# A change to a kernel

A Trainium2 kernel in raw Bass. Each change is traced through the code before it is run; then its result is given, and at the end why.

## The inputs

The reference program's inputs, by name, type and shape:

~~~text
x: float32 [3125, 256]
src: int32 [50000]
dst: int32 [50000]
L0_gnn_weight: float32 [256, 256]
L0_gnn_bias: float32 [256]
L1_gnn_W_conv: float32 [256, 128]
L1_gnn_b_conv: float32 [128]
L1_gnn_W_lin: float32 [128, 64]
L1_gnn_b_lin: float32 [64]
L1_gnn_W_dec1: float32 [64, 128]
L1_gnn_b_dec1: float32 [128]
L1_gnn_W_dec2: float32 [128, 256]
L1_gnn_b_dec2: float32 [256]
L2_gnn_W1: float32 [256, 256]
L2_gnn_b1: float32 [256]
L2_gnn_W2: float32 [256, 256]
L2_gnn_b2: float32 [256]
L2_gnn_a: float32 [1]
L3_gnn_W_gc: float32 [256, 256]
L3_gnn_b_gc: float32 [256]
L3_gnn_W_res: float32 [256, 256]
L3_gnn_b_res: float32 [256]
L3_gnn_Wg: float32 [256, 64]
L3_gnn_bg: float32 [64]
L3_gnn_w1: float32 [64, 256, 512]
L3_gnn_b1: float32 [64, 512]
L3_gnn_w2: float32 [64, 512, 256]
L3_gnn_b2: float32 [64, 256]
L3_gnn_gamma: float32 [256]
L3_gnn_beta: float32 [256]
~~~

## The kernel

This version passes the check below. Parts that the changes do not touch are left out, as marked.

~~~python
from contextlib import ExitStack
import concourse.bass as bass
from concourse import mybir
ALU = mybir.AluOpType
ACT = mybir.ActivationFunctionType
AX = mybir.AxisListType
F32 = mybir.dt.float32
F32R = mybir.dt.float32r
BF16 = mybir.dt.bfloat16
F16 = mybir.dt.float16
I32 = mybir.dt.int32
U32 = mybir.dt.uint32
U8 = mybir.dt.uint8
P = 128
# ... lines 15 to 25 left out
    def tile(self, i):
        assert self.n in (0, self.per_tile), (self.n, self.per_tile)
        self.base, self.n = self.past + i * self.per_tile, 0
    def done(self, ins):
        self.n += 1
        ins.then_inc(self.sem, 1)
        self.eng.wait_ge(self.sem, self.base + self.n)
def gnn_program(nc, A, out):
    x, src, dst = A["x"], A["src"], A["dst"]
    N, F = x.shape
    E = src.shape[0]
    T = (N + P - 1) // P
    NP = T * P
    LAST = N - (T - 1) * P
    EC = (E + P - 1) // P
    EG = (EC + P - 1) // P
    HC = A["L1_gnn_W_conv"].shape[1]
    HL = A["L1_gnn_W_lin"].shape[1]
    NE, _, H = A["L3_gnn_w1"].shape
    HT = H // P
    KF = F // P
    PARTS = 2
# ... lines 48 to 53 stand in the diff
    UNROLL, PAIR = 4, 2
    TURN = 9
    TURNS = -(-T // TURN)
    SPLIT = 5
    CUT = (T + 1) // 2 * P
    ROUND = 3
    TURNED = P + 2
    ROUNDS = -(-T // ROUND)
    MAXCH = TOP * N // P + NE
    MAXCH = -(-MAXCH // RING) * RING
    ZROWS = -(-(MAXCH + RING) // (T - 3))
    NCH = MAXCH + RING
    PART_BITS = 16
    PART = (1 << PART_BITS) // RING + 1
    assert all(n * PART >> PART_BITS == n // RING and n * PART < 1 << 24 for n in range(MAXCH + RING))
    YROWS = -(-TOP * NP // (P * (T - 3)))
    TRASH = NCH * P
    assert FIELDS * FW >= N and FW == 4 * 87 and FW + 1 < BANK and T % 2 == 1 and T % SPLIT == 0 and NCH <= P and F == 256 and HC == P
    a_fwd = nc.dram_tensor("counts_src_on_rows", (T, P, T * P), F32, kind="Internal").ap()
    a_rev = nc.dram_tensor("counts_dst_on_rows", (T, P, T, P), F32, kind="Internal").ap()
    a_fwd2 = nc.dram_tensor("rests_src_on_rows", (T, P, T * P), F32, kind="Internal").ap()
    a_rev2 = nc.dram_tensor("rests_dst_on_rows", (T, P, T, P), F32, kind="Internal").ap()
# ... lines 76 to 78 left out
    with ExitStack() as ctx:
# ... lines 80 to 82 left out
        def S(name):
            if name not in sems:
                sems[name] = ctx.enter_context(nc.semaphore(name))
            return sems[name]
# ... lines 87 to 89 left out
        identF = sb("identF", [P, P])
# ... lines 91 to 96 left out
        wcv = sb("wcv", [P, KF, HC])
        wln = sb("wln", [P, HL])
        wd1 = sb("wd1", [HL, HC])
# ... lines 100 to 107 left out
        col = {k: sb("col_" + k, [P, 1]) for k in ("conv", "lin", "dec1", "a")}
        col_h1 = sb("col_h1", [P, KF])
        wlnT = sb("wlnT", [HL, P])
        wld = sb("wld", [P, HC])
# ... lines 112 to 189 left out
        words = [None, None]
        for n in range(2):
            words[n], at = view(xsb, at, FW + 2, I32)
# ... lines 193 to 277 left out
        psum = ctx.enter_context(nc.psum_tensor("psum", [P, 8, BANK], F32))
# ... lines 279 to 291 left out
            return [hi > t for _, hi in COMBINED].index(True)
        PHASES = ["load", "table"]
        def digit(m):
            return digits[:, m, :].bitcast(U8).rearrange("p (c b) -> p b c", b=4)[:, 0:BYTES, :]
        def fields_of(rows, m):
            return rows[:, 0:FIELDS * FW].rearrange("p (b m c) -> p b m c", m=FIELDS // BYTES, c=FW)[:, :, m, :]
        def of_field(v, n):
            return v[:, n * FW:(n + 1) * FW]
        def turned_tiles(b_par, r):
            s = 2 + 3 * ((TURNS * b_par + r) % 2)
            return s, range(r * TURN, min(T, (r + 1) * TURN))
        def groups_of(e, b):
            v = e.value_load(tab[0:1, bass.ds(b, 1)], min_val=0, max_val=(1 << 30) - 1)
            more = (v >> 9) & 127
            start = e.snap(e.to_reg((v >> 16) * UNROLL), min_val=0, max_val=1 << 15)
            middle = e.snap(e.to_reg(start + (more >> 1) * (2 * UNROLL)), min_val=0, max_val=1 << 15)
            upto = e.snap(e.to_reg(start + more * UNROLL + UNROLL), min_val=0, max_val=1 << 15)
            return e.snap(e.to_reg((v & 511) - start), min_val=-(1 << 15), max_val=511), start, middle, upto
        def next_groups(e, b, start):
            v = e.value_load(tab[0:1, bass.ds(b, 1)], min_val=0, max_val=(1 << 30) - 1)
            more = e.snap(e.to_reg((v >> 7) & 508), min_val=0, max_val=508)
            middle = e.snap(e.to_reg((more & 504) + start), min_val=0, max_val=1 << 15)
# ... lines 314 to 320 stand in the diff
        def heavy_join(e, n):
            e.drain().then_inc(S("heavy_joined"), 1)
            e.wait_ge(S("heavy_joined"), 5 * n)
        SIGNALS = {
            "scaled": ["l0", "h2b"], "part0": ["split", "l0", "l1", "h1a", "h1b", "h2a", "h2b"],
            "summed": ["l0", "l1", "h1a", "h1b", "h2a", "h2b", "l3"],
            "g_turned": ["l0", "l1", "h1b", "l3"], "pre": ["l0", "l1", "l3"], "x_turned": ["l0", "l3"],
            "proj": ["l0", "h1b"], "inner": ["l1", "h1b"], "inner_read": ["l1", "h1b"],
            "normed": ["l0", "l1", "h2b"], "negative": ["l0"], "exped": ["l0"], "active": ["h1b"],
            "x4_made": ["l3"], "x4_turned": ["l3"], "x4T": ["l3"], "logits": ["l3"],
            "x4_kept": ["l3"], "top": ["l3"]}
        SIGNALS["part1"] = SIGNALS["part0"]
        SIGNALS["sum_read"] = SIGNALS["low"] = SIGNALS["summed"]
        SIGNALS["gT"], SIGNALS["xT"] = SIGNALS["g_turned"], SIGNALS["x_turned"]
        SIGNALS["moments"] = SIGNALS["eps"] = SIGNALS["rstd"] = SIGNALS["x_kept"] = SIGNALS["normed"]
        def past(ph, name):
            return T * SIGNALS[name].index(ph)
        def block_of(ph, par):
            return (SIGNALS["summed"].index(ph) + par) % 2
        def block_loads(ph, i, par):
            return 8 * (past(ph, "summed") + i - block_of(ph, par)) + 16
# ... lines 342 to 344 left out
        def nothing(i, par):
            pass
        def tiles(e, body):
            pipeline(e, [(0, body)])
        def pipeline(e, stages, whole=None, unrolled=False):
            depth = max(lag for lag, _ in stages)
            def turn(it, par, known):
                todo = [(lambda f=f, lag=lag: f(it(lag), (par + lag) % 2)) for lag, f in stages
                        if not known or 0 <= it(lag) < T]
                if whole is None:
                    for f in todo:
                        f()
                else:
                    whole(it, par, todo, known)
            pairs = 0 if unrolled else (T - depth) // 2
            for n in range(depth):
                turn(lambda lag, n=n: n - lag, n % 2, True)
            if pairs:
                with e.Fori(0, pairs) as j:
                    for u in range(2):
                        turn(lambda lag, u=u: 2 * j + (depth + u - lag), (depth + u) % 2, False)
            for n in range(depth + 2 * pairs, T + depth):
                turn(lambda lag, n=n: n - lag, n % 2, True)
        def load_biases(e):
# ... lines 369 to 372 left out
            lot += [(bgb[:, :], A["L3_gnn_bg"].rearrange("(a f) -> a f", a=1).to_broadcast([P, NE])),
                    (col["conv"][:, :], A["L1_gnn_b_conv"].rearrange("(p a) -> p a", a=1)),
                    (col["lin"][0:HL, :], A["L1_gnn_b_lin"].rearrange("(p a) -> p a", a=1)),
                    (col["dec1"][:, :], A["L1_gnn_b_dec1"].rearrange("(p a) -> p a", a=1)),
                    (col_h1[:, 0:1], A["L2_gnn_b1"][0:P].rearrange("(p a) -> p a", a=1)),
                    (col_h1[:, 1:2], A["L2_gnn_b1"][P:2 * P].rearrange("(p a) -> p a", a=1)),
                    (col["a"][:, :], A["L2_gnn_a"].rearrange("(p a) -> p a", a=1).to_broadcast([P, 1]))]
# ... lines 380 to 462 left out
        def pe_moe(e):
            for h in range(HT):
                mm = e.transpose(psum[:, 5, h * NE:(h + 1) * NE], b1rows[:, h * P:(h + 1) * P], identF[0:NE, 0:NE])
            mm.then_inc(S("b1_turned"), 1)
            e.wait_ge(S("chunk_experts"), 1)
            e.transpose(psum[0:1, 6, 0:P], ecol[:, 0:1], identF[:, :]).then_inc(S("chunk_experts_up"), 1)
# ... lines 469 to 471 left out
            def turn(j, n):
                e.wait_ge(S(f"rows_in{n}"), 16 * j + 16)
                for k in range(KF):
                    mm = e.transpose(turned[n][:, k * P:(k + 1) * P], xin[n][:, k * P:(k + 1) * P], identF[:, :])
# ... lines 476 to 497 left out
            def chunks(j, ends=False, starts=False):
                for n in range(RING):
# ... lines 500 to 507 left out
                    if n == 0 and starts:
                        e.wait_ge(S("inputs_loaded"), 16 * (LOADS + 2))
                        for a in range(2):
                            mm = e.transpose(pids[a], pick_rows[0:NCH, :, a], identF[0:NCH, 0:NCH])
# ... lines 512 to 526 left out
        def act_moe(e):
            e.wait_ge(S("b1_turned"), 1)
            e.activation(b1T[:, :, :].rearrange("p h x -> p (h x)"), psum[:, 5, 0:HT * NE], ACT.Copy)\
# ... lines 530 to 533 left out
            def gelu(c, n):
                ex = e.value_load(etab[0:1, bass.ds(c, 1)], min_val=0, max_val=NE - 1)
                e.wait_ge(S("hidden_summed"), c + 1)
                for h in range(HT):
                    mm = e.activation(hTs[n][:, h, :], summed[n][:, h * P:(h + 1) * P], ACT.Gelu,
                                      bias=b1T[:, h, bass.ds(ex, 1)])
# ... lines 540 to 556 left out
            for g, (lo, hi) in enumerate(OUT):
                e.wait_ge(S("out_shift"), g + 1)
                for t in range(lo, hi):
                    e.activation(X4[:, t, :], X4[:, t, :], ACT.Identity, scale=out_r[:, t:t + 1], bias=out_shift[:, t:t + 1])\
                        .then_inc(S("out_made"), 1)
        def dve_moe(e, st):
# ... lines 563 to 565 left out
            st.done(e.tensor_scalar(eint[0:1, 0:1], pages[0:1, 0:1], -1.0, float(PART), ALU.add, ALU.mult))
# ... lines 567 to 610 left out
            for g, (lo, hi) in enumerate(COMBINED):
                e.tensor_tensor(X4[:, lo:hi, :], X4[:, lo:hi, :], G[:, :].unsqueeze(1).to_broadcast([P, hi - lo, F]), ALU.subtract)\
# ... lines 613 to 622 left out
            diagonal = identF[:, :].unsqueeze(1).to_broadcast(halves)
# ... lines 624 to 677 left out
        def _(e):
# ... lines 679 to 690 left out
                load(r[k:k + 1, EG - 1, 0:E - full * P], a[full * P:E].rearrange("(c e) -> c e", c=1))
            e.wait_ge(ld, n[0])
            e.sem_inc(S("edges_loaded"), 1)
            e.wait_ge(S("pads_set"), 3)
            phase_end(e, "load")
            load(X[:, 0:T - 1, :], x[0:(T - 1) * P, :].rearrange("(t p) f -> p t f", p=P))
            load(X[0:LAST, T - 1, :], x[(T - 1) * P:N, :])
            for w, k in ((wl0, "L0_gnn_weight"), (wcv, "L1_gnn_W_conv"), (wh1, "L2_gnn_W1"), (wh2, "L2_gnn_W2"),
                         (wgc, "L3_gnn_W_gc"), (wrs, "L3_gnn_W_res"), (wgt, "L3_gnn_Wg")):
                load(w[:, :, :], A[k].rearrange("(k p) f -> p k f", p=P))
            for w, k in ((wln, "L1_gnn_W_lin"), (wd1, "L1_gnn_W_dec1"), (wd2, "L1_gnn_W_dec2")):
                load(w[:, :], A[k])
            load(b1rows[:, :], A["L3_gnn_b1"])
            n[0] += 16 * load_biases(None)
            def zero_rows(buf, c, n):
                e.dma_start(buf[bass.ds(c * P, n * P), :].rearrange("(p k) f -> p k f", p=P),
                            zrow[:, :].bitcast(F32).unsqueeze(1).to_broadcast([P, n, F]))\
                    .then_inc(S("rows_zeroed"), 16)
            phase_end(e, "table")
            e.dma_start(ids[0:NCH * P, :].rearrange("(p c) a -> p (c a)", p=P), G[:, 0:2 * NCH])\
                .then_inc(ld, 16)
# ... lines 712 to 718 stand in the diff
            def store_rows(i, par):
                if isinstance(i, int) and i == T - 2:
                    first_block()
                e.wait_ge(S("lower_cast"), 2 * (i + 1))
                e.wait_ge(S("upper_cast"), i + 1)
                e.dma_start(a_rev[bass.ds(band_of(i, par), 1), :, :, :].rearrange("a p s c -> p (a s c)"),
                            band_rows[par][:, :].bitcast(F32))\
                    .then_inc(S(f"rows_stored_{par}"), 16)
            def store_cols(i, par):
# ... lines 728 to 734 stand in the diff
                    e.wait_ge(S(f"cols_stored_{par}"), 16 * (T // 2 + 1 - par))
            e.wait_ge(S("heavy_known"), 1)
            is_heavy = e.value_load(heavy[0:1, 0:1], min_val=0, max_val=1)
            with e.If(is_heavy > 0):
                counts_stored()
                for h in range(2):
                    e.wait_ge(S(f"block_in0{h}"), 16)
                heavy_join(e, 1)
                with e.Fori(0, T) as b:
                    e.wait_ge(S("rest_turned"), 2 * ROUNDS * (b + 1))
                    band = e.value_load(order[0:1, bass.ds(b, 1)], min_val=0, max_val=T - 1)
                    for n, (rev, fwd) in enumerate(((a_rev, a_fwd), (a_rev2, a_fwd2))):
                        e.dma_start(rev[bass.ds(band, 1), :, :, :].rearrange("a p s c -> p (a s c)"),
                                    band_rows[n][:, :].bitcast(F32))\
                            .then_inc(S("rest_stored"), 16)
                        e.dma_start(fwd[bass.ds(band, 1), :, :].rearrange("a p c -> p (a c)"), band_cols[n][:, :].bitcast(F32))\
                            .then_inc(S("rest_stored"), 16)
                e.wait_ge(S("rest_stored"), 64 * T)
                e.dma_start(blk[0][:, :].bitcast(F32), a_fwd[0:1, :, :].rearrange("a p c -> p (a c)"))\
                    .then_inc(S("block_again"), 16)
                e.wait_ge(S("block_again"), 16)
# ... lines 756 to 801 left out
        def _(e):
# ... lines 803 to 805 left out
            for g in range(EG):
                e.transpose(psum[:, 0, g * P:(g + 1) * P], src_rows[:, g * P:(g + 1) * P], identF[:, :])
                mm = e.transpose(psum[:, 1, g * P:(g + 1) * P], dst_rows[:, g * P:(g + 1) * P], identF[:, :])
            mm.then_inc(S("edges_turned"), 1)
            e.wait_ge(S("chunk_ends"), 2)
            for g in range(EG):
                e.matmul(psum[0:32, 2, g * P:(g + 1) * P], chunk_lo[:, g * 32:(g + 1) * 32], identF[:, :],
                         start=True, stop=True)
                mm = e.matmul(psum[0:32, 3, g * P:(g + 1) * P], chunk_hi[:, g * 32:(g + 1) * 32], identF[:, :],
# ... lines 815 to 817 left out
            for k in range(2):
                mm = e.transpose(psum[0:1, 4, k * 32:(k + 1) * 32], bandcol[0:32, k:k + 1], identF[0:32, 0:32])
# ... lines 820 to 850 left out
                        s, tiles_ = turned_tiles(par, r)
                        for k, t in enumerate(tiles_):
                            o = k % 3 * TURNED
                            mm = e.matmul(psum[:, s + k // 3, o:o + TURNED], band_rows[par][:, t * P:(t + 1) * P],
                                          identR[:, :], start=True, stop=True)
                        mm.then_inc(S("band_transposed"), 1)
                return do
            ends_of = [groups_of(e, 0), None]
            def band(it, par, side, known):
                b = it(0)
                first, middle, last = side if side else (lambda: None,) * 3
                def amid():
                    middle()
                    if b + 1 < T:
                        ends_of[1 - par] = next_groups(e, b + 1, ends_of[par][3])
                first()
                if b < T:
                    chunks(b, par, ends_of[par], amid)
                else:
                    middle()
                last()
# ... lines 872 to 881 stand in the diff
                heavy_join(e, 1)
                with e.Fori(0, T) as b:
                    _, before, _, upto = groups_of(e, b)
                    e.wait_ge(S("rest_turned"), 2 * ROUNDS * b)
                    e.wait_ge(S("rest_degrees"), b)
                    for q in range(NB):
                        w = min(BANK, NP - q * BANK)
                        e.matmul(psum[:, q, 0:w], zrow[:, 0:P], zrow[:, 0:w], start=True, stop=True)
                    with e.Fori(before, upto) as k:
                        e.wait_ge(S("wide_ready"), (FIELDS + 1) * (k + 1))
                        for q in range(NB):
                            w = min(BANK, FIELDS * FW - q * BANK)
                            mm = e.matmul(psum[:, q, 0:w], one_d[:, 0, :], wide_s[:, q * BANK:q * BANK + w],
                                          start=False, stop=True, skip_group_check=True)
                        mm.then_inc(S("wide_used"), 1)
                    e.matmul(psum[:, 7, 0:2 * T], zrow[:, 0:P], zrow[:, 0:2 * T], start=True, stop=True)\
                        .then_inc(S("wide_summed"), 1)
                    e.wait_ge(S("plane1_made"), b + 1)
                    for n in range(2):
                        for r in range(ROUNDS):
                            e.wait_ge(S("rest_turned"), 2 * ROUNDS * b + ROUNDS * n + r)
# ... lines 903 to 941 left out
                        mm.then_inc(S("half_used"), 1)
                    m = k - lo
                    if gap and m % gap == gap - 1 and m // gap < len(side) and k < hi - 1:
                        side[m // gap]()
                if hi == T:
                    if own:
                        mm = e.matmul(o, identR[:, 0:P],
                                      XS[:, bass.ds(i, 1), :, 0:Fw].rearrange("p a s f -> p (a s) f"),
                                      start=False, stop=True, skip_group_check=True)
                    mm.then_inc(S("tile_summed"), 1)
            def sides(spec, it, par):
                return [(lambda f=f, lag=lag: f(it(lag), (par + lag) % 2)) for lag, f in spec[4]
                        if not isinstance(it(0), int) or 0 <= it(lag) < T]
            def last_known(spec):
                return T - READY[spec[0]]
            def sums(specs):
                for q, spec in enumerate(specs):
                    ph = spec[0]
                    depth = max([lag for lag, _ in spec[4]] or [0])
                    after = specs[q + 1] if q + 1 < len(specs) else None
                    before = specs[q - 1][0] if q else "split"
                    def of(n):
                        return sides(spec, lambda lag: n - lag, n % 2)
# ... lines 965 to 971 stand in the diff
                        add(spec, None, 2, 0, of(1) + of(2))
                    first = max(3, depth)
                    for n in range(3, first):
                        full(n)
                    pairs = 0 if ph == "l3" else (T - first) // 2
                    if pairs:
                        with e.Fori(0, pairs) as j:
                            for u in range(2):
                                par = (first + u) % 2
                                add(spec, None, 2 * j + (first + u), par,
                                    sides(spec, lambda lag, u=u: 2 * j + (first + u - lag), par))
                    for n in range(first + 2 * pairs, T):
                        full(n)
                    if after is None:
                        for n in range(T, T + depth):
                            for f in of(n):
                                f()
                        continue
                    known = last_known(spec)
                    fill = [(i, k) for i in range(2) for k in range(known)]
                    cut_at = [len(fill) * u // (depth + 1) for u in range(depth + 2)]
                    for u in range(depth + 1):
# ... lines 994 to 1004 left out
            def turn(ph, need, sig, o, a, nt):
                def step(i, par):
                    e.wait_ge(S("tile_" + need), past(ph, need) + i + 1)
                    v = a[par] if isinstance(a, list) else a
                    for k in range(nt):
                        mm = e.transpose(o[:, k * P:(k + 1) * P], v[:, k * P:(k + 1) * P], identF[:, :])
# ... lines 1011 to 1036 left out
            def own_turned(i, par):
                e.wait_ge(S("tile_x_kept"), past("h2b", "x_kept") + i + 1)
                for k in range(KF):
                    mm = e.transpose(pT2[:, k * P:(k + 1) * P],
                                     X[:, i, k * P:(k + 1) * P], identF[:, :])
# ... lines 1042 to 1049 left out
            sums([("l0", XSa, F, False, [
# ... lines 1051 to 1053 left out
                (3, dense("l0", ["xT"], "proj", [o[:, 0:HC] for o in pD2], two(tT2, wcv)))]),
                  ("l1", XSb, HC, True, [
                (2, dense("l1", ["inner_read"], "pre", pD[0], [(tT[:, 1, :], wd2[:, :])])),
                (1, turn("l1", "sum_read", "g_turned", pT, G, 1)),
                (1, dense("l1", ["gT"], "inner", pdec, [(wld[:, :], tT[:, 0, :])]))]),
# ... lines 1059 to 1074 left out
        def _(e):
# ... lines 1076 to 1079 left out
            def read_words(b, par):
# ... lines 1081 to 1084 left out
                e.activation(words[par][:, 0:FW + 1], psum[:, par, 0:FW + 1], ACT.Copy)\
                    .then_inc(S("words_read"), 1)
            def out_rounds(lo, hi):
                def do(b, par):
                    if lo == 0:
                        e.wait_ge(S(f"cols_stored_{par}"), 8 * (b - par))
                    for r in range(lo, hi):
                        e.wait_ge(S("band_transposed"), TURNS * b + r + 1)
                        s, tiles_ = turned_tiles(par, r)
                        full = len(tiles_) // 3
                        for at, banks, n in ((0, full, 3), (full, 1, len(tiles_) % 3)):
                            if n == 0:
                                continue
                            turned = psum[:, s + at:s + at + banks, 0:n * TURNED].rearrange("p g (t c) -> p g t c", c=TURNED)
                            t0 = r * TURN + 3 * at
                            e.activation(outdeg_by[:, bass.ds(b, 1), t0:t0 + n * banks]
                                         .rearrange("p a (g t) -> p (a g) t", t=n), turned[:, :, :, P], ACT.Copy)
                            last = e.activation(band_cols[par][:, t0 * P:(t0 + n * banks) * P]
                                                .rearrange("p (g t c) -> p g t c", t=n, c=P), turned[:, :, :, 0:P], ACT.Copy)
                        last.then_inc(S("band_turned"), 1)
                return do
            def cast_upper(b, par):
                if not (isinstance(b, int) and b < 2):
                    e.wait_ge(S("band_transposed"), TURNS * (b - 1))
                e.wait_ge(S(f"rows_stored_{par}"), 8 * (b - par))
# ... lines 1110 to 1122 stand in the diff
                heavy_join(e, 1)
                with e.Fori(0, T) as b:
                    e.wait_ge(S("rest_stored"), 64 * b)
                    e.wait_ge(S("wide_summed"), b + 1)
                    e.activation(band_rows[0][:, :], psf[:, 0:NP], ACT.Copy).then_inc(S("plane0_made"), 1)
                    for n in range(2):
                        for r in range(ROUNDS):
                            w = min(T, (r + 1) * ROUND) - r * ROUND
                            e.wait_ge(S("rest_transposed"), 2 * ROUNDS * b + ROUNDS * n + r + 1)
                            e.activation(band_cols[n][:, r * ROUND * P:(r * ROUND + w) * P]
                                         .rearrange("p (t c) -> p t c", c=P),
                                         psum[:, 0, 0:w * TURNED].rearrange("p (t c) -> p t c", c=TURNED)[:, :, 0:P],
                                         ACT.Copy).then_inc(S("rest_turned"), 1)
                    e.activation(outdeg_by[:, bass.ds(b, 1), :].rearrange("p a t -> p (a t)"),
                                 psum[:, 7, 0:2 * T].rearrange("p (t two) -> p t two", two=2)[:, :, 0],
                                 ACT.Copy).then_inc(S("rest_degrees"), 1)
                heavy_join(e, 2)
                heavy_join(e, 3)
            def pick(v, par):
                return v[par] if isinstance(v, list) else v
            def split_a(ph, need, a, XS, w):
                def do(i, par):
                    e.wait_ge(S("tile_" + need), past(ph, need) + i + 1)
                    e.activation(XS[:, bass.ds(i, 1), 0, 0:w].rearrange("p a f -> p (a f)"), pick(a, par), ACT.Copy)\
                        .then_inc(S("tile_part0"), 1)
                return do
            def low(ph, w, scale):
                def do(i, par):
                    e.wait_ge(S("tile_summed"), past(ph, "summed") + i + 1)
                    e.wait_ge(S("tile_sum_read"), past(ph, "sum_read") + i)
                    e.activation(Lo[:, 0:w], agg[block_of(ph, par)][:, w:2 * w], ACT.Copy, scale=scale[:, bass.ds(i, 1)])\
                        .then_inc(S("tile_low"), 1)
                return 1, do
            def copy(ph, need, sig, o, a, func=ACT.Copy, **kw):
                def do(i, par):
                    e.wait_ge(S("tile_" + need), past(ph, need) + i + 1)
                    e.activation(o, pick(a, par), func, **kw).then_inc(S("tile_" + sig), 1)
                return do
            def run(ph, stages):
                pipeline(e, stages, unrolled=True)
            def flat(t):
                return t[:, :, :].rearrange("p k c -> p (k c)")
            for t in range(T):
                if t % SPLIT == 0:
# ... lines 1167 to 1175 stand in the diff
                       (4, split_a("l0", "scaled", V2[:, 0:HC], XSb, HC))])
            run("l1", [low("l1", HC, dis),
                       (1, copy("l1", "g_turned", "gT", tT[:, 0, :], pT[:, 0:P], ACT.Relu, bias=col["conv"][:, :])),
                       (1, copy("l1", "inner", "inner_read", tT[:, 1, :], pdec, ACT.Relu, bias=col["dec1"][:, :])),
                       (2, split_a("l1", "normed", Xn, XSa, F))])
            run("h1a", [low("h1a", F, binv), (1, split_a("h1a", "sum_read", G[:, :], XSb, F))])
            def biased(i, par):
                e.wait_ge(S("tile_inner"), past("h1b", "inner") + i + 1)
                for h in range(KF):
                    mm = e.activation(V[:, h * P:(h + 1) * P], pT2[:, h * P:(h + 1) * P], ACT.Identity, bias=col_h1[:, h:h + 1])
                mm.then_inc(S("tile_inner_read"), 1)
            run("h1b", [low("h1b", F, dinv), (2, split_a("h1b", "proj", pD2, XSa, F)),
                        (1, copy("h1b", "g_turned", "gT", flat(tT), pT)), (1, biased)])
            run("h2a", [low("h2a", F, binv), (1, split_a("h2a", "sum_read", G[:, :], XSb, F))])
            run("h2b", [low("h2b", F, dinv), (2, split_a("h2b", "scaled", G2[:, :], XSa, F))])
            def gap_exp(i, par):
                e.wait_ge(S("picks_made"), i + 1)
                if i:
                    e.wait_ge(S("gates_made"), 3 * i)
                e.activation(exps[:, 0:1], top_val[:, i, 0:1], ACT.Exp, scale=-1.0, bias=top_val[:, i, 1:2])\
                    .then_inc(S("gap_exped"), 1)
            run("l3", [low("l3", F, ndst), (2, gap_exp), (1, copy("l3", "x_turned", "xT", flat(tT2), pT2)),
                       (1, copy("l3", "g_turned", "gT", flat(tT), pT)),
                       (1, copy("l3", "x4_turned", "x4T", flat(tT3), px4))])
            act_moe(e)
        @block.vector
        def _(e):
            st = Steps(e, S("dve_setup"))
            e.memset(zrow[:, :].bitcast(U32), 0).then_inc(S("pads_set"), 1)
            st.done(e.memset(src_rows_i, FAR))
            st.done(e.memset(dst_rows_i, FAR))
            e.sem_inc(S("pads_set"), 1)
            st.done(e.memset(X[:, T - 1, :], 0.0))
            e.sem_inc(S("pads_set"), 1)
            e.memset(mhalf[:, :], -0.5)
            e.memset(ones[:, :], 1.0)
            e.memset(onesB[:, :], 1.0)
            e.memset(identR[:, P:P + 1].bitcast(F32), 1.0)
            e.memset(identR[:, P + 1:TURNED].bitcast(F32), 0.0)
            for n in range(2):
                e.memset(band_rows[n][:, FIELDS * FW:NP].bitcast(F32), 0.0)
# ... lines 1217 to 1227 stand in the diff
            e.wait_ge(S("edges_loaded"), 1)
            e.tensor_copy(src_rows, src_rows_i).then_inc(S("rows_float"), 1)
            e.tensor_copy(dst_rows, dst_rows_i).then_inc(S("rows_float"), 1)
            e.wait_ge(S("rows_float"), 2)
            phase_end(e, "load")
            ends = scr1[:, 0:2 * EG]
            d3 = dst_rows.rearrange("c (g e) -> c g e", g=EG)
            st.done(e.tensor_reduce(ends[:, 0:EG], d3, AX.X, ALU.min))
            st.done(e.tensor_reduce(ends[:, EG:2 * EG], d3, AX.X, ALU.max))
            e.tensor_copy(chunk_lo.rearrange("p (g b) -> p g b", g=EG),
                          ends[:, 0:EG].unsqueeze(2).to_broadcast([P, EG, 32])).then_inc(S("chunk_ends"), 1)
            e.tensor_copy(chunk_hi.rearrange("p (g b) -> p g b", g=EG),
                          ends[:, EG:2 * EG].unsqueeze(2).to_broadcast([P, EG, 32])).then_inc(S("chunk_ends"), 1)
            e.wait_ge(S("edges_turned"), 1)
            st.done(e.tensor_copy(srccol, psum[:, 0, 0:EG * P]))
            st.done(e.tensor_copy(icol, srccol))
            st.done(e.tensor_scalar(icol, icol, 2, None, ALU.arith_shift_right))
            st.done(e.tensor_scalar(icol, icol, 754.0, None, ALU.mult))
            st.done(e.tensor_scalar(icol, icol, 16, None, ALU.arith_shift_right))
            st.done(e.tensor_copy(fcol, icol))
            st.done(e.scalar_tensor_tensor(scol, fcol, float(-FW), srccol, ALU.mult, ALU.add))
            st.done(e.tensor_scalar(icol, icol, 11.0, None, ALU.mult))
            st.done(e.tensor_scalar(icol, icol, 5, None, ALU.arith_shift_right))
            st.done(e.scalar_tensor_tensor(icol, fcol, 3.0, icol, ALU.mult, ALU.subtract))
# ... lines 1252 to 1254 left out
            st.done(e.tensor_scalar(pairs_d, dcol.unsqueeze(2).to_broadcast([P, EG * P, 2]), float(-(NP // 2)), None, ALU.add))
# ... lines 1256 to 1260 left out
            st.done(e.scalar_tensor_tensor(in_band[B, :], psum[B, 3, :], bandcol[B, 2:3], in_band[B, :],
                                           ALU.is_ge, ALU.mult))
            BIG = float(EG * P)
# ... lines 1264 to 1267 left out
            e.tensor_scalar(bandcol[B, 0:1], bandcol[B, 4:5], BIG, float(EC - 1), ALU.add, ALU.min)\
# ... lines 1269 to 1276 left out
            st.done(e.tensor_tensor(scr1[0:1, 0:32], br[:, 32:64], br[:, 0:32], ALU.subtract))
            groups = words[0][0:1, 0:32]
            st.done(e.tensor_scalar(groups, scr1[0:1, 0:32], float(UNROLL - 1), None, ALU.add))
# ... lines 1280 to 1284 left out
            st.done(e.tensor_tensor(br[:, 32:64], br[:, 64:96], scr1[0:1, 0:32], ALU.subtract))
# ... lines 1286 to 1315 left out
            def wide(b, k, chunk, by):
                for u in range(by):
                    c = chunk(u)
                    e.wait_ge(S("wide_used"), k + u)
                    e.tensor_scalar(one_d[:, 0, :], nodes[:, bass.ds(b * P, P)], float(NP // 2), dcol[:, bass.ds(c, 1)],
                                    ALU.add, ALU.is_equal).then_inc(S("wide_ready"), 1)
                    for n in range(FIELDS):
                        e.tensor_scalar(of_field(wide_s, n), iota_f, float(n * FW), srccol[:, bass.ds(c, 1)],
# ... lines 1324 to 1327 left out
            def cut(b, par):
# ... lines 1329 to 1332 left out
                for m, mask in enumerate(MASKS):
                    e.tensor_scalar(digits[:, m, :], words[par][:, 0:FW], mask, 3 * m, ALU.bitwise_and,
# ... lines 1335 to 1340 left out
            pipeline(e, [(0, first_half), (1, cut), (0, next_ends), (0, second_half), (2, nothing)], unrolled=True)
# ... lines 1342 to 1365 left out
            with e.If(is_heavy > 0):
                heavy_join(e, 1)
                with e.Fori(0, T) as b:
                    chunk_loop(e.value_load(order[0:1, bass.ds(b, 1)], min_val=0, max_val=T - 1), wide, groups_of(e, b), 1, 3, UNROLL)
                    e.wait_ge(S("plane0_made"), b + 1)
                    e.tensor_tensor(band_rows[1][:, :], psum[:, :, :].rearrange("p b c -> p (b c)")[:, 0:NP],
                                    band_rows[0][:, :].bitcast(F32), ALU.subtract).then_inc(S("plane1_made"), 1)
# ... lines 1373 to 1378 left out
            st.done(e.scalar_tensor_tensor(dinv[:, :], outdeg[:, :], 0.5, dinv[:, :], ALU.is_ge, ALU.mult))
            st.done(e.scalar_tensor_tensor(binv[:, :], indeg[:, :], 0.5, binv[:, :], ALU.is_ge, ALU.mult))
# ... lines 1381 to 1384 left out
            def split_v(ph, a, XS, w, i):
                e.wait_ge(S("tile_part0"), past(ph, "part0") + i + 1)
                e.tensor_tensor(XS[:, bass.ds(i, 1), 1, 0:w].rearrange("p a f -> p (a f)"), a,
                                XS[:, bass.ds(i, 1), 0, 0:w].rearrange("p a f -> p (a f)").bitcast(F32),
                                ALU.subtract).then_inc(S("tile_part1"), 1)
# ... lines 1390 to 1401 left out
            def norm(ph, i, a, o):
# ... lines 1403 to 1405 left out
                e.tensor_scalar(o, a, mv[:, 0:1], rstd[:, 0:1], ALU.subtract, ALU.mult)\
                    .then_inc(S("tile_normed"), 1)
                e.wait_ge(S("tile_normed"), past(ph, "normed") + i + 1)
            def prelu(st, o, a, tmp):
                st.done(e.tensor_scalar(tmp, a, 0.0, col["a"][:, 0:1], ALU.min, ALU.mult))
                return e.scalar_tensor_tensor(o, a, 0.0, tmp, ALU.max, ALU.add)
            for t in range(T):
# ... lines 1413 to 1415 left out
                e.scalar_tensor_tensor(XSa[:, t, 1, :], X[:, t, :], nsrc[:, t:t + 1], XSa[:, t, 0, :].bitcast(F32),
                                       ALU.mult, ALU.subtract).then_inc(S("tile_part1"), 1)
            e.wait_ge(S("norms_ready"), T // SPLIT + 2)
            def run(ph, stages):
                pipeline(e, stages, unrolled=True)
# ... lines 1421 to 1432 left out
            def l0_split(i, par):
                e.wait_ge(S("tile_proj"), past("l0", "proj") + i + 1)
                e.wait_ge(S("tile_part1"), past("l0", "part1") + i)
                e.tensor_scalar(V2[:, 0:HC], pD2[par][:, 0:HC], tcol(dis, i), None, ALU.mult)\
                    .then_inc(S("tile_scaled"), 1)
                e.wait_ge(S("tile_scaled"), past("l0", "scaled") + i + 1)
                split_v("l0", V2[:, 0:HC], XSb, HC, i)
            run("l0", [(1, l0_sum), (2, l0_norm), (4, l0_split)])
            st1 = Steps(e, S("tile_steps"), 3, 4 * T)
            def l1_sum(i, par):
                read_sum("l1", i, par, HC, dis)
# ... lines 1444 to 1496 left out
            e.memset(rooms[:, 0, :], float(P))
            e.memset(rooms[:, 1, :], float(CAP))
            e.memset(pages, float(NE))
            e.memset(page_rows, float(P))
            st.done(e.tensor_scalar(ends_at, iota_e[:, :], float(P), float(P), ALU.mult, ALU.add))
            st.done(e.tensor_scalar(page_expert, iota_e[:, :], pcol[:, 0:1], None, ALU.is_equal))
            st.done(e.tensor_scalar(page_end, pcol[:, 0:1], float(P), float(P), ALU.mult, ALU.add))
# ... lines 1504 to 1539 left out
            def l3_slots(i, par):
# ... lines 1541 to 1547 left out
                st5.done(e.tensor_tensor(past_room, rank.unsqueeze(1).to_broadcast(pair), rooms, ALU.is_ge))
                e.tensor_tensor(rows_of, rank, room, ALU.subtract).then_inc(S("ranks_read"), 1)
                st5.done(e.tensor_tensor(new, taken, room, ALU.is_gt))
                st5.done(e.tensor_tensor_scan(so_far, ones[:, 0:NE], new, 0.0, ALU.mult, ALU.add))
                st5.done(e.tensor_scalar(new_end, so_far, pages[:, 0:1], float(P), ALU.add, ALU.mult))
                st5.done(e.tensor_tensor(further, new_end, ends_at, ALU.subtract))
                st5.done(e.scalar_tensor_tensor(past_room[:, 0, :], further, float(-P), past_room[:, 0, :], ALU.add, ALU.mult))
# ... lines 1555 to 1567 left out
            pipeline(e, [(2, l3_top), (1, l3_sum), (2, l3_slots), (1, l3_x4)], unrolled=True)
            dve_moe(e, st)
        @block.gpsimd
        def _(e):
            e.memset(identF[:, :], 0.0).then_inc(S("ident_set"), 1)
            e.wait_ge(S("ident_set"), 1)
            e.affine_select(out=identF[:, :], in_=identF[:, :], compare_op=ALU.not_equal, fill=1.0, base=0,
# ... lines 1575 to 1592 left out
            e.affine_select(out=vmask[:, :], in_=vmask[:, :], compare_op=ALU.is_ge, fill=0.0, base=LAST - 1,
                            pattern=[[0, P]], channel_multiplier=-1).then_inc(S("masks_set"), 1)
            e.affine_select(out=valid[:, :], in_=valid[:, :], compare_op=ALU.is_ge, fill=0.0, base=N - 1,
# ... lines 1596 to 1603 left out
            e.iota(rows_free[:, :, 0], [[1, P]], base=TOP * NP, channel_multiplier=NCH,
                   allow_small_or_imprecise_dtypes=True).then_inc(S("masks_set"), 1)
            e.memset(rows_free[:, :, 1], 0.0).then_inc(S("masks_set"), 1)
            e.memset(minus[:, :], -1.0).then_inc(S("masks_set"), 1)
            e.iota(pcol[:, :], [[0, 1]], base=0, channel_multiplier=1, allow_small_or_imprecise_dtypes=True)\
                .then_inc(S("masks_set"), 1)
            e.wait_ge(S("iotas_set"), 5)
            e.wait_ge(S("masks_set"), 13)
            phase_end(e, "load")
            phase_end(e, "table")
            e.sem_inc(S("onehots_used"), UNROLL)
            e.sem_inc(S("band_turned"), 1)
            def cast(b, par):
                e.wait_ge(S("words_read"), b + 1)
                carry_wait(e)
                e.tensor_copy(indeg[:, bass.ds(band_of(b, par), 1)], words[par][:, FW:FW + 1]).then_inc(S("degree_kept"), 1)
                if not (isinstance(b, int) and b < 2):
                    e.wait_ge(S("band_transposed"), TURNS * (b - 1))
                e.wait_ge(S(f"rows_stored_{par}"), 8 * (b - par))
                carry_wait(e)
                for m in range(2):
# ... lines 1625 to 1631 stand in the diff
                e.tensor_tensor(nsrc[:, b], nsrc[:, b], mhalf[:, b], ALU.pow).then_inc(S("norms_ready"), 1)
            e.wait_ge(S("degrees_read"), 2)
            for n in (ndst, dis):
                e.tensor_tensor(n[:, :], n[:, :], mhalf[:, :], ALU.pow).then_inc(S("norms_ready"), 1)
            e.wait_ge(S("heavy_known"), 1)
            is_heavy = e.value_load(heavy[0:1, 0:1], min_val=0, max_val=1)
            with e.If(is_heavy > 0):
                heavy_join(e, 1)
                heavy_join(e, 2)
                e.wait_ge(S("degrees_again"), 3)
                e.tensor_tensor(nsrc[:, :], nsrc[:, :], mhalf[:, :], ALU.pow).then_inc(S("norms_again"), 1)
                e.wait_ge(S("norms_again"), 1)
                heavy_join(e, 3)
            e.wait_ge(S("norms_ready"), T // SPLIT + 2)
            def norm_tile(ph, lag):
                def body(i, par):
                    e.wait_ge(S("tile_moments"), past(ph, "moments") + i + 1)
                    carry_wait(e)
                    e.tensor_scalar(ve[:, :], mv[:, 1:2], EPS, None, ALU.add).then_inc(S("tile_eps"), 1)
                    e.wait_ge(S("tile_eps"), past(ph, "eps") + i + 1)
                    e.tensor_tensor(rstd[:, :], ve[:, :], mhalf[:, 0:1], ALU.pow).then_inc(S("tile_rstd"), 1)
                    e.wait_ge(S("tile_normed"), past(ph, "normed") + i + 1)
                    e.tensor_copy(X[:, bass.ds(i, 1), :].rearrange("p a f -> p (a f)"), Xn[par])\
                        .then_inc(S("tile_x_kept"), 1)
                pipeline(e, [(lag, body)], unrolled=True)
# ... lines 1657 to 1684 left out
            def l3_pages(i, par):
# ... lines 1686 to 1688 left out
                e.tensor_tensor(rooms, rooms, taken.unsqueeze(1).to_broadcast([P, TOP, NE]), ALU.subtract).then_inc(done, 1)
# ... lines 1690 to 1703 left out
            pipeline(e, [(2, l3_gates), (2, l3_first), (1, l3_keep), (2, l3_scatter), (2, l3_last), (2, l3_ids)], unrolled=True)
# ... lines 1705 to 1724 left out
~~~

## The check

Each version is built for the chip and then run in the instruction-level simulator with its race detector on. The run must end, and the outputs must be finite and agree with the reference within bounds. A version can fail by a data race, a semaphore race, a deadlock, NaN or inf, wrong values, a read of memory that it has not written, or a refusal by the build. The simulator fills memory that was never written with NaN and refuses most reads of bytes that still belong to an earlier tile.

## Change 1, to the kernel above

~~~diff
--- before.py
+++ after.py
@@ -48,6 +48,7 @@
     BANK = 512
     NB = (NP + BANK - 1) // BANK
     TPB = BANK // P
+    SHIFT = T // 2 - 2
     FIELDS, BYTES = 9, 3
     MASKS = (0x070707, 0x383838, 0xC0C0C0)
     FW = 348
@@ -314,7 +315,7 @@
             upto = e.snap(e.to_reg(start + UNROLL + more), min_val=0, max_val=1 << 15)
             return e.snap(e.to_reg((v & 511) - start), min_val=-(1 << 15), max_val=511), start, middle, upto
         def band_of(i, par):
-            return i >> 1 if par == 0 else T - 1 - (i >> 1)
+            return T - 1 - (i >> 1) if par == 0 else ((i >> 1) + SHIFT) % (T // 2)
         def phase_end(e, name):
             e.drain().then_inc(S("phases_ended"), 1)
             e.wait_ge(S("phases_ended"), 5 * (PHASES.index(name) + 1))
@@ -712,7 +713,7 @@
             assert n[0] == 16 * LOADS
             e.wait_ge(ld, 16 * (LOADS + 1))
             def first_block():
-                e.wait_ge(S("cols_stored_0"), 16)
+                e.wait_ge(S("cols_stored_1"), 16 * (T // 2 - SHIFT + 1))
                 for h, (lo, hi) in enumerate(HALVES):
                     e.dma_start(blk[0][:, lo:hi].bitcast(F32), a_fwd[0:1, :, lo:hi].rearrange("a p c -> p (a c)"))\
                         .then_inc(S(f"block_in0{h}"), 16)
@@ -728,7 +729,7 @@
                 e.wait_ge(S("band_turned"), TURNS * (i + 1) + 1)
                 e.dma_start(a_fwd[bass.ds(band_of(i, par), 1), :, :].rearrange("a p c -> p (a c)"), band_cols[par][:, :].bitcast(F32))\
                     .then_inc(S(f"cols_stored_{par}"), 16)
-            pipeline(e, [(1, store_rows), (2, store_cols)])
+            pipeline(e, [(1, store_rows), (2, store_cols)], unrolled=True)
             def counts_stored():
                 for par in range(2):
                     e.wait_ge(S(f"rows_stored_{par}"), 16 * (T // 2 + 1 - par))
@@ -872,10 +873,6 @@
             pipeline(e, [(2, turn_rounds(0, 1)), (2, turn_rounds(1, TURNS)), (2, nothing)], band, unrolled=True)
             e.wait_ge(S("degrees_summed"), 1)
             e.matmul(psum[:, 0, 0:2], ones[:, :], totals[:, :], start=True, stop=True).then_inc(S("edges_summed"), 1)
-            e.transpose(psum[0:HL, 4, 0:P], wln[:, :], identF[:, :]).then_inc(S("dec_turned"), 1)
-            e.wait_ge(S("dec_joined"), 1)
-            e.matmul(psum[:, 4, P:P + HC], wlnT[:, :], wd1[:, :], start=True, stop=True)
-            e.matmul(psum[:, 4, P + HC:P + HC + 1], wd1[:, :], col["lin"][0:HL, :], start=True, stop=True).then_inc(S("dec_turned"), 1)
             e.wait_ge(S("heavy_known"), 1)
             is_heavy = e.value_load(heavy[0:1, 0:1], min_val=0, max_val=1)
             with e.If(is_heavy > 0):
@@ -965,7 +962,12 @@
                     def full(n):
                         add(spec, before if n == 0 else None, n, n % 2, of(n))
                     if q == 0:
+                        e.transpose(psum[0:HL, 4, 0:P], wln[:, :], identF[:, :]).then_inc(S("dec_turned"), 1)
                         full(0)
+                        e.wait_ge(S("dec_joined"), 1)
+                        e.matmul(psum[:, 4, P:P + HC], wlnT[:, :], wd1[:, :], start=True, stop=True)
+                        e.matmul(psum[:, 4, P + HC:P + HC + 1], wd1[:, :], col["lin"][0:HL, :], start=True, stop=True)\
+                            .then_inc(S("dec_turned"), 1)
                         full(1)
                         full(2)
                     else:
@@ -1110,13 +1112,6 @@
                 e.wait_ge(S("digits_cut"), len(MASKS) * (b + 1))
                 e.activation(fields_of(band_rows[par], 2), digit(2), ACT.Copy).then_inc(S("upper_cast"), 1)
             pipeline(e, [(1, read_words), (2, out_rounds(0, 2)), (1, cast_upper), (2, out_rounds(2, TURNS)), (3, nothing)])
-            e.wait_ge(S("dec_turned"), 1)
-            e.activation(wlnT[:, :], psum[0:HL, 4, 0:P], ACT.Copy).then_inc(S("dec_joined"), 1)
-            e.wait_ge(S("dec_turned"), 2)
-            e.activation(wld[:, :], psum[:, 4, P:P + HC], ACT.Copy).then_inc(S("dec_joined"), 1)
-            e.activation(col["dec1"][:, :], psum[:, 4, P + HC:P + HC + 1], ACT.Identity, bias=col["dec1"][:, :])\
-                .then_inc(S("dec_joined"), 1)
-            e.wait_ge(S("dec_joined"), 3)
             e.wait_ge(S("heavy_known"), 1)
             is_heavy = e.value_load(heavy[0:1, 0:1], min_val=0, max_val=1)
             with e.If(is_heavy > 0):
@@ -1167,9 +1162,16 @@
                     e.wait_ge(S("norms_ready"), t // SPLIT + 1)
                 e.activation(XSa[:, t, 0, :], X[:, t, :], ACT.Copy, scale=nsrc[:, t:t + 1])\
                     .then_inc(S("tile_part0"), 1)
+            e.wait_ge(S("dec_turned"), 1)
+            e.activation(wlnT[:, :], psum[0:HL, 4, 0:P], ACT.Copy).then_inc(S("dec_joined"), 1)
             e.wait_ge(S("norms_ready"), T // SPLIT + 2)
             for par in range(2):
                 e.wait_ge(S(f"rows_stored_{par}"), 16 * (T // 2 + 1 - par))
+            e.wait_ge(S("dec_turned"), 2)
+            e.activation(wld[:, :], psum[:, 4, P:P + HC], ACT.Copy).then_inc(S("dec_joined"), 1)
+            e.activation(col["dec1"][:, :], psum[:, 4, P + HC:P + HC + 1], ACT.Identity, bias=col["dec1"][:, :])\
+                .then_inc(S("dec_joined"), 1)
+            e.wait_ge(S("dec_joined"), 3)
             run("l0", [low("l0", F, ndst), (1, copy("l0", "g_turned", "gT", flat(tT), pT)),
                        (3, copy("l0", "x_turned", "xT", flat(tT2), pT2)),
                        (2, copy("l0", "negative", "exped", G2[:, :], U[:, :], ACT.Exp)),
@@ -1217,11 +1219,14 @@
             e.wait_ge(S("ident_set"), 2)
             st.done(e.tensor_copy(identR[:, 0:P], identF[:, :]))
             e.wait_ge(S("iotas_set"), 5)
-            halves_i, odd_i, back_i = [words[0][0:32, k * 33:(k + 1) * 33] for k in range(3)]
+            halves_i, odd_i, back_i, wrap_i = [words[0][0:32, k * 33:(k + 1) * 33] for k in range(4)]
             st.done(e.tensor_scalar(halves_i, order[:, :], 1, None, ALU.arith_shift_right))
             st.done(e.tensor_scalar(odd_i, order[:, :], 1, None, ALU.bitwise_and))
             st.done(e.tensor_scalar(back_i, halves_i, -2.0, float(T - 1), ALU.mult, ALU.add))
-            st.done(e.tensor_tensor(back_i, back_i, odd_i, ALU.mult))
+            st.done(e.tensor_scalar(wrap_i, halves_i, float(T // 2 - SHIFT), float(-(T // 2)), ALU.is_ge, ALU.mult))
+            st.done(e.tensor_tensor(wrap_i, wrap_i, back_i, ALU.subtract))
+            st.done(e.scalar_tensor_tensor(wrap_i, wrap_i, float(SHIFT), odd_i, ALU.add, ALU.mult))
+            st.done(e.tensor_tensor(back_i, back_i, wrap_i, ALU.add))
             st.done(e.tensor_tensor(order[:, :], back_i, halves_i, ALU.add))
             st.done(e.tensor_scalar(bandcol[0:32, 2:3], order[:, 32:33], float(P), None, ALU.mult))
             st.done(e.tensor_scalar(bandcol[0:32, 3:4], order[:, 32:33], float(P), float(P - 1), ALU.mult, ALU.add))
@@ -1625,7 +1630,7 @@
                     e.wait_ge(S("digits_cut"), len(MASKS) * b + m + 1)
                     carry_wait(e)
                     e.tensor_copy(fields_of(band_rows[par], m), digit(m)).then_inc(S("lower_cast"), 1)
-            pipeline(e, [(1, cast), (3, nothing)])
+            pipeline(e, [(1, cast), (3, nothing)], unrolled=True)
             e.wait_ge(S("degrees_read"), 1)
             for g in range(T // SPLIT):
                 b = slice(g * SPLIT, (g + 1) * SPLIT)
~~~

### Trace

1. The diff, hunk by hunk:
 - `SHIFT = T // 2 - 2` is new.
 - `band_of` changes its map. It feeds the indices of `a_rev`, `a_fwd` and `indeg`.
 - `first_block` waits on `cols_stored_1` instead of `cols_stored_0`.
 - The sync store pipeline becomes unrolled.
 - The PE's decoder transpose and two matmuls (bank 4, `dec_turned`) move from before the heavy test into `sums`, around `full(0)`.
 - ACT's three copies (`wlnT`, `wld`, `col["dec1"]`, with `dec_joined`) move past the heavy branch and the split loop.
 - DVE computes `order` with a fourth slice, `wrap_i`.
 - The gpsimd `cast` pipeline becomes unrolled.

2. Constants. T is odd and a multiple of 5, `FIELDS * FW` = 3132 is at least N, and `band_rows[n][:, FIELDS * FW:NP]` is written. These fit T = 25: NP = 3200, T//2 = 12, SHIFT = 10, TURNS = 3.

3. Is `band_of` still a permutation? Even i: 0→24, 2→23, 12→18, 24→12. Odd i: 1→10, 3→11, 5→0, 7→1, 23→(11+10)%12 = 9. The evens cover 12..24 and the odds 0..11. Every band is written once.

4. Does `order` agree with it? halves = b>>1 and back = 24-2·halves.
 - Even b: the multiply by `odd_i` zeroes `wrap_i`, so order = 24-halves: b=0 gives 24, b=24 gives 12.
 - b=1: wrap = 0-24 = -24, then +10 = -14; back = 24-14 = 10; order = 10.
 - b=5: halves 2, is_ge 2 gives -12, back 20, wrap -32, then -22; back -2; order 0.
 - b=23: halves 11, wrap -12-2 = -14, then -4; back -2; order 9.
 All match. Entries past T stay non-negative: b=25 gives 10, b=31 gives 13. Small integers are exact in VectorE's fp32 arithmetic.

5. Is `wrap_i` legal and written before it is read? It occupies columns 99..131 of `words[0]`, which is FW+2 = 350 wide. Its first instruction writes it from `halves_i`. Each step is in `st.done`, which increments and waits, so same-engine read-after-write is covered. All operands start at partition 0 in SBUF. The list has four slices for four names.

6. Could the register form of `band_of` meet `%`? Both changed callers, sync and gpsimd, now receive Python integers. In ACT's looped pipeline, `out_rounds` indexes `outdeg_by` by b, and `cast_upper` does not use `band_of`. Part of `read_words` is left out. Its printed copy goes to `words[par]`, not to a band index.

7. Does unrolling sync change order or miss `first_block`? Depth is 2. Turn n runs `store_rows(n-1)` and `store_cols(n-2)`. `i == T - 2` = 23 arrives once, at n=24, as it did in the looped form's tail, where pairs = 11. The gpsimd `cast` runs b=0..24 with the same waits: b=2 waits `band_transposed` 3, b=24 waits 69, and b=24 waits `rows_stored_0` 192. `bass.ds` takes an integer base here.

8. Does `first_block` read a stored row? Band 0 is i=5, the third store on `cols_stored_1` after i=1 and 3. The wait is 16·(12-10+1) = 48. By n=24, stores through i=21 may have been issued. Could a later store's engine increments fill the 48? The Trainium skill's DMA page warns of exactly this when DMAs in flight share a semaphore. Store i=7 waits `band_turned` ≥ 25. ACT's `out_rounds` for b=7 first waits `cols_stored_1` ≥ 8·(7-1) = 48. So store 5 has landed wholly before store 7 is issued; likewise b=5 waits for 32. The value 48 can only mean i=1, 3 and 5 complete. This suspicion closes on ACT's `8 * (b - par)` wait.

9. Chunk tables follow position. `groups_of(e, 0)` now describes band 24 and `next_groups` chains from its end. The difference `(v & 511) - start` is allowed down to -(1<<15), so descending bands fit. The `tab` assembly is partly left out; its printed inputs come from `bandcol` columns computed from the new `order`.

10. Decoder handshake, run by hand. After `degrees_summed` and the heavy test, the PE transposes `wln` into bank 4: `dec_turned`=1. It goes on to `full(0)`, which needs block 0 and the split tiles. ACT issues all 25 `tile_part0` copies before waiting on `dec_turned`, so DVE can produce the `tile_part1` values. ACT then writes `wlnT`: `dec_joined`=1. ACT's next waits are `norms_ready` and `rows_stored_*`, fed by gpsimd and sync. After `full(0)` the PE waits for 1 and issues both matmuls: `dec_turned`=2. ACT makes `wld` and `dec1`: `dec_joined` 2 and 3. ACT then enters `run("l0")`, where `low(0)` waits `tile_summed` ≥ 1, already produced. Is there a cycle? Tile 0 has no side stages, since its lags are at least 1, and it needs no l0 evacuation by ACT. None appears.

11. Can different increments meet those semaphore waits? ACT's increments 2 and 3 follow `dec_turned` 2, which follows the PE's wait for `dec_joined` 1. The PE's second `dec_turned` follows ACT's first `dec_joined`, itself after ACT's wait for 1. Both orders are closed.

12. Bank 4. The last transposed round, b=24 and r=2, has s=2 and seven tiles, so banks 2, 3 and 4. ACT reads them before `band_turned`. The new transpose, like the old one, comes after `degrees_summed`. The DVE lines between are left out; the sum needs the last `outdeg_by`, whose group is signalled by its last copy. A collision could come from ACT's bank 4 read meeting another PE write. The accumulator bank of `full(0)` and `full(1)` is in left-out lines, so whether it avoids bank 4 is unseen. A side stage of `full(1)` waits for tile 0's sum read. The printed ACT program reaches `low` only after `dec_joined` 3; DVE's full `read_sum` wait is left out. In the heavy case the PSUM sweep now precedes this use, separated by `heavy_join`.

13. Waits lost with the removed blocks. The PE used to learn through `dec_joined` that ACT had left the band loop. `full(0)` still learns it through the split tiles: `tile_part1` follows `tile_part0`, issued after that loop. `wld` and `dec1` are used in l1, after ACT's wait for 3 and its later l0 signals. `wlnT` is covered for the PE by `dec_joined` 1. `wln`, `wlnT` and `wld` are separate `sb` buffers. The second start=True matmul clears bits but not data, by the Trainium skill's PSUM page, so `wld`'s columns survive.

14. Weighing. Map and table agree, the early block wait counts exactly, and the handshake has no cycle. The riskiest new access is bank 4 during the first l0 tiles. `dec_turned`/`dec_joined` and ACT's wait for 3 before `run("l0")` order it against printed work, leaving the hidden bank layout and block-load lines as residual risk. The forecast is a pass.

Verdict before the run: it passes the check (chance of passing: 77 in 100).

### Result

The version passed the check. It also gave the right result on a Trainium2 chip.

## Why change 1 passed

A near version failed with a data race:

~~~text
PsumBankConflict: PSUM bank conflict (core 0): Activation READ(psum) and the earlier PE WRITE(psum) both use PSUM bank 4, partitions 0-31, and nothing orders them: the earlier instruction is PE instruction #1651 and engine Activation is only synchronized with PE instructions through #1650.
Prior Instruction I-5330 :  PE Matmult out=[dt.float32@psum_set+2048:[[4096, 64], [1, 128]]] in=[dt.float32@identF_set:[[128, 128], [1, 128]], dt.float32@wln_set:[[64, 128], [1, 64]]] start_tensor_calc=True stop_tensor_calc=True is_transpose=True tile_size=(128, 64) tile_position=(0, 0)  update:S[dec_turned]++1
[cut]
~~~

From that version to this one:

~~~diff
--- before.py
+++ after.py
@@ -961,12 +961,12 @@
                         return sides(spec, lambda lag: n - lag, n % 2)
                     def full(n):
+                        add(spec, before if n == 0 else None, n, n % 2, of(n))
+                    if q == 0:
                         e.transpose(psum[0:HL, 4, 0:P], wln[:, :], identF[:, :]).then_inc(S("dec_turned"), 1)
-                        add(spec, before if n == 0 else None, n, n % 2, of(n))
+                        full(0)
                         e.wait_ge(S("dec_joined"), 1)
                         e.matmul(psum[:, 4, P:P + HC], wlnT[:, :], wd1[:, :], start=True, stop=True)
                         e.matmul(psum[:, 4, P + HC:P + HC + 1], wd1[:, :], col["lin"][0:HL, :], start=True, stop=True)\
                             .then_inc(S("dec_turned"), 1)
-                    if q == 0:
-                        full(0)
                         full(1)
                         full(2)
~~~

The easiest place to break is PSUM bank 4. ACT copies `wld` and `col["dec1"]` out of it while the PE is already in l0. In this version the decoder work stands under `if q == 0:` around `full(0)`, so it is issued once. The transpose raises `dec_turned` to 1. The PE then waits for `dec_joined` 1, and the second matmul raises `dec_turned` to 2. ACT waits for 2 before it reads `wld` and `col["dec1"]` out of bank 4, and the decoder transpose is not issued again.

The near version had the transpose, wait and matmuls inside `full(n)`, so `full(1)` issued the transpose again with no wait between the matmuls of `full(0)` and it. The message says ACT "is only synchronized with PE instructions through #1650" and that the conflicting write is #1651, with `is_transpose=True` and `S[dec_turned]++1`. Likely #1650 is the second matmul of `full(0)` and #1651 is the transpose of `full(1)`. The ACT instruction is cut from the message; the `wld` or `dec1` copy is likely.

The deciding rule is in the message: two engines on one bank and the same partitions need an order. The PSUM page says the same per bank and quadrant. What the near version does on a chip is not run. This version also gave the right result on a chip.

The trace in hindsight. The forecast was right. Steps 10 to 12 decided it: one `dec_turned`/`dec_joined` handshake, then bank 4. 

Step 12 rested on left-out lines for the l0 accumulator banks and DVE's `read_sum` wait. Step 10's "Tile 0 has no side stages, since its lags are at least 1" rested partly on l0 lags that are not printed, and step 9 on the unprinted `tab` assembly. The pass settles that the checker found no conflict or cycle there in the path it ran; whether that run took the heavy branch is not shown. Step 8's count holds: 48 on `cols_stored_1` is i = 1, 3 and 5, and ACT's `8 * (b - par)` gives 48 at b = 7.

To carry over. When one-time PSUM work moves into a builder with a per-tile helper, count how often each write is issued, and check that no repeat reaches a bank another engine still reads after its last semaphore wait.
